# A change to a kernel

A Trainium2 kernel in raw Bass. Each change is traced through the code before it is run; then its result is given, and at the end why.

## The inputs

From the reference program:

~~~python
kernel_name = 'mk_xattn_ffn_d1_seqx_r4_bff9a6'
~~~

The reference program's inputs, by name, type and shape:

~~~text
x: float32 [8, 112, 256]
ctx_1024: float32 [8, 375, 256]
mask_Bx1xSxS2_ff0: float32 [8, 1, 112, 375]
L0_xattn_wo_w: float32 [256, 256]
L0_xattn_wo_b: float32 [256]
L0_ffn_gw: float32 [256, 32]
L0_ffn_gb: float32 [32]
L0_ffn_w1: float32 [32, 256, 128]
L0_ffn_b1: float32 [32, 128]
L0_ffn_w3: float32 [32, 256, 128]
L0_ffn_b3: float32 [32, 128]
L0_ffn_w2: float32 [32, 128, 256]
L0_ffn_b2: float32 [32, 256]
L0_ffn_sw1: float32 [256, 256]
L0_ffn_sb1: float32 [256]
L0_ffn_sw3: float32 [256, 256]
L0_ffn_sb3: float32 [256]
L0_ffn_sw2: float32 [256, 256]
L0_ffn_sb2: float32 [256]
~~~

## The kernel

This version passes the check below. Parts that the changes do not touch are left out, as marked.

~~~python
from contextlib import ExitStack
import concourse.bass as bass
from concourse import mybir
ALU = mybir.AluOpType
ACT = mybir.ActivationFunctionType
AX = mybir.AxisListType
F32 = mybir.dt.float32
F32R = mybir.dt.float32r
U32 = mybir.dt.uint32
I32 = mybir.dt.int32
P = 128
BANK = 512
HEADS = 16
TOPK = 4
KEEP_GROUPS = 4
GROUPS = 8
EPS = 1e-5
NEWTON = 3
BIG = 3.0e38
def xattn_moe_kernel(nc, x, ctx, mask, wo_w, wo_b, gw, gb, w1, b1, w3, b3, w2, b2,
                     sw1, sb1, sw3, sb3, sw2, sb2, out):
    B, S, D = x.shape
    SK = ctx.shape[1]
    SKE = SK + SK % 2
    KT = 3
    KP = SK // KT
    KP_EVEN = KP // 16 * 16
    DH = D // HEADS
    DK = D // P
    E, _, INTER = w1.shape
    VC = 32
    NSH = sw1.shape[1] // INTER
    NE = E + NSH
    GE = E // GROUPS
    T = B * S
    NCH = 2
    CB = B // NCH
    CT = CB * S
    assert KP * KT == SK and INTER == P and DK == 2 and DH == 16 and NSH == 2 and CT <= BANK and B % 2 == 0
    HPQ = 4
    QPB = HEADS // HPQ
    NQ = B * QPB
    RING = 2 * HPQ
    WARM = 2
    POOL_HEADS, ACT_HEADS = (0, 1, 2), (3,)
    BIAS_AT, WO_AT = 3, 5
    PHASES = ((0, B // 2), (B // 2, B))
    PB = B // 2
    ROUTED_AT = (("xT0", 22), ("xT1", 22), ("logit", 23), ("rank", 31))
    EXP_AT = 25
    FIRST_ROWS = 8
    def ring_units():
        units = [("q", 0), ("k0", 0), ("k1", 0)]
        for p in range(NQ + 1):
            if p:
                units += [("prob", HPQ * (p - 1) + j) for j in range(HPQ)]
            units += closing(p)
        return units + [("ctxT", B - 1)]
    def closing(p):
        b, r = p // QPB, p % QPB
        units = []
        if p < NQ and r < 3 and b + 1 < B:
            units.append((("k0", "k1", "q")[r], b + 1))
        if p < NQ and r == 3 and b:
            units.append(("ctxT", b - 1))
        return units + [(kind, 0) for kind, at in ROUTED_AT if at == p]
    UNIT = {u: n for n, u in enumerate(ring_units())}
    PART = P
    NBLK = -(-((TOPK * T + E * (PART - 1)) // PART) * PART // P)
    NWORD = -(-NBLK * P // (4 * PART))
    LIM = -(-T // PART)
    SHARES = (4, 2, 2, 2)
    STEP = 32
    N_ZERO = -(-NBLK // 4)
    DR = D + 8
    TAG = D + TOPK
    xs = nc.dram_tensor("expert_rows", (NBLK * P, DR), F32, kind="Internal").ap()
    ys = nc.dram_tensor("expert_out", (TOPK * T + NBLK * P, D), F32, kind="Internal").ap()
    with ExitStack() as st:
        def sb(name, shape, dt=F32):
            return st.enter_context(nc.sbuf_tensor(name, shape, dt))
        def sem(name):
            return st.enter_context(nc.semaphore(name))
        ps = st.enter_context(nc.psum_tensor("ps", [P, 8, BANK], F32))
# ... lines 85 to 177 left out
        scores = sem("scores")
        masked = sem("masked")
        by_pool = sem("by_pool")
        by_act = sem("by_act")
        valued = sem("valued")
        sums_ok = sem("sums_ok")
        turned = sem("turned")
# ... lines 185 to 212 left out
        S_BANK, T_BANK, SUM_BANK, AUX_BANK = 0, HPQ, HPQ + 2, HPQ + 3
        LOGITS = SUM_BANK
        TT = nc.vector.tensor_tensor
        def over_e(ap, shape):
            return ap.unsqueeze(2).to_broadcast(shape)
        def tables(chained):
            nc.vector.memset(ones_e[:], 1.0)
            chained(nc.vector.memset(over[:, 0:4 * NWORD // LIM + 1, :], 1.0))
            unit = over[:].rearrange("p e l -> p (e l)")[:, 0:4 * NWORD]
            chained(nc.vector.tensor_tensor_scan(count1[:], unit, unit, 0.0, ALU.mult, ALU.add))
            nc.vector.tensor_scalar(copies[:], count1[:, 0:TOPK], -1.0, float(T), ALU.add, ALU.mult)
            chained(nc.vector.tensor_scalar(full[:], count1[:, 0:LIM], -1.0, float(PART), ALU.add, ALU.mult))
        def lower_logits(chained, logits):
            chained(TT(lg[:], logits, gb_sb[:].unsqueeze(1).to_broadcast([S, PB, E]), ALU.add))
            chained(nc.vector.tensor_reduce(lmax[:], lg[:], AX.X, ALU.max))
            TT(lg[:], lg[:], over_e(lmax[:], [S, PB, E]), ALU.subtract).then_inc(lmax_ok, 1)
        def softmax(chained):
            chained(nc.vector.tensor_reduce(esum[:], ex[:], AX.X, ALU.add))
            chained(nc.vector.reciprocal(lmax[:], esum[:]))
            chained(TT(sc[:], ex[:], over_e(lmax[:], [S, PB, E]), ALU.mult))
        def fours():
            return sc[:].rearrange("s b (g f) -> s (b g) f", f=GE)
        def pairs_of_groups(chained):
            TT(pmax[:], fours()[:, :, 0:2], fours()[:, :, 2:4], ALU.max)
            chained(TT(pmin[:], fours()[:, :, 0:2], fours()[:, :, 2:4], ALU.min))
        def group_scores(chained):
            TT(top1[:], pmax[:, :, 0], pmax[:, :, 1], ALU.max)
            TT(lowm[:], pmax[:, :, 0], pmax[:, :, 1], ALU.min)
            chained(TT(highm[:], pmin[:, :, 0], pmin[:, :, 1], ALU.max))
            chained(TT(top2[:], lowm[:], highm[:], ALU.max))
            chained(TT(gs[:].rearrange("s b g -> s (b g)"), top1[:], top2[:], ALU.add))
        def sort_best(chained, f, values):
            lo = PHASES[f][0]
            for b in range(PB):
                ins = nc.vector.max(best[:, lo + b, :], values[:, b, :])
            chained(ins)
        def narrow(tile_, width):
            return tile_[:].rearrange("s b e -> s (b e)")[:, 0:PB * width].rearrange("s (b w) -> s b w", w=width)
        def against_limit(chained, f, values, width, count):
            lo, hi = PHASES[f]
            lim = best[:, lo:hi, count - 1:count].to_broadcast([S, PB, width])
            TT(narrow(above, width), values, lim, ALU.is_gt)
            chained(TT(narrow(equal, width), values, lim, ALU.is_equal))
        def count_equals(chained, width, starts):
            nc.vector.tensor_reduce(n_above[:], narrow(above, width), AX.X, ALU.add)
            chained(nc.vector.tensor_tensor_scan(prefix[:].rearrange("s b e -> s (b e)")[:, 0:PB * width],
                                                 starts[:].rearrange("s b w -> s (b w)"),
                                                 narrow(equal, width).rearrange("s b w -> s (b w)"), 0.0, ALU.mult, ALU.add))
            chained(TT(narrow(prefix, width), narrow(prefix, width), over_e(n_above[:], [S, PB, width]), ALU.add))
        def take(chained, chosen, width, count):
            chained(nc.vector.scalar_tensor_tensor(narrow(equal, width), narrow(prefix, width), float(count),
                                                   narrow(equal, width), ALU.is_le, ALU.mult))
            return TT(chosen, narrow(above, width), narrow(equal, width), ALU.add)
        def kept_scores(chained):
            k4 = keep[:].rearrange("s b g -> s (b g)").unsqueeze(2).to_broadcast([S, PB * GROUPS, GE])
            km4 = keepm[:].rearrange("s b g -> s (b g)").unsqueeze(2).to_broadcast([S, PB * GROUPS, GE])
            m4 = msc[:].rearrange("s b (g f) -> s (b g) f", f=GE)
            chained(nc.vector.tensor_scalar(keepm[:], keep[:], -1.0, None, ALU.add))
            chained(TT(m4, fours(), k4, ALU.mult))
            chained(TT(m4, m4, km4, ALU.add))
        def chosen_weights(f):
            lo, hi = PHASES[f]
            TT(cw[:, lo:hi, 0:E], sc[:], sel[:, lo:hi, :].bitcast(F32), ALU.mult).then_inc(cw_ok, 1)
        def every(ap):
            return ap[0:S].unsqueeze(1).to_broadcast([S, PB, E])
        def first_blocks(chained, counts):
            chained(TT(over[:], counts.unsqueeze(2).to_broadcast([P, E, LIM]),
                       full[:].unsqueeze(1).to_broadcast([P, E, LIM]), ALU.is_gt))
            chained(nc.vector.tensor_reduce(had[:], over[:], AX.X, ALU.add))
            chained(nc.vector.tensor_tensor_scan(ends[:], ones_e[:], had[:], 0.0, ALU.mult, ALU.add))
            chained(nc.vector.tensor_scalar(free[:, 0:1], ends[:, E - 1:E], -1.0, float(NBLK), ALU.mult, ALU.add))
            chained(nc.vector.tensor_scalar(ends[:], ends[:], free[:, 0:1], None, ALU.add))
            chained(TT(shift[:], ends[:], had[:], ALU.subtract))
            chained(nc.vector.tensor_scalar(base1[:], shift[:], float(PART), 1.0, ALU.mult, ALU.add))
        def first_keys(chained, ranks):
            lo, hi = PHASES[0]
            chained(TT(key[:, lo:hi, :], ranks, every(base1[:]), ALU.add))
            chained(TT(key[:, lo:hi, :], key[:, lo:hi, :], sel[:, lo:hi, :].bitcast(F32), ALU.mult))
        def first_state(chained, counts):
            nc.vector.tensor_scalar(held[:], counts, 1.0, None, ALU.add)
            nc.vector.tensor_scalar(tail1[:], shift[:], float(PART), None, ALU.mult)
            chained(nc.vector.scalar_tensor_tensor(room[:], had[:], float(PART), counts, ALU.mult, ALU.subtract))
        def more_blocks(chained, counts):
            chained(nc.vector.scalar_tensor_tensor(base1[:], held[:], -1.0, counts, ALU.add, ALU.add))
            chained(TT(over[:], base1[:].unsqueeze(2).to_broadcast([P, E, LIM]),
                       full[:].unsqueeze(1).to_broadcast([P, E, LIM]), ALU.is_gt))
            chained(nc.vector.tensor_reduce(blocks[:], over[:], AX.X, ALU.add))
            chained(TT(shift[:], blocks[:], had[:], ALU.subtract))
            chained(nc.vector.tensor_tensor_scan(ends[:], ones_e[:], shift[:], 0.0, ALU.mult, ALU.add))
            chained(nc.vector.tensor_scalar(free[:, 1:2], ends[:, E - 1:E], -1.0, free[:, 0:1], ALU.mult, ALU.add))
            chained(nc.vector.tensor_scalar(ends[:], ends[:], free[:, 1:2], None, ALU.add))
            chained(TT(shift[:], ends[:], blocks[:], ALU.subtract))
            nc.vector.scalar_tensor_tensor(base1[:], shift[:], float(PART), held[:], ALU.mult, ALU.add)
            chained(nc.vector.scalar_tensor_tensor(tail1[:], shift[:], -float(PART), tail1[:], ALU.mult, ALU.add))
        def more_keys(chained, ranks):
            lo, hi = PHASES[1]
            chained(TT(msc[:], ranks, every(room[:]), ALU.is_lt))
            TT(msc[:], msc[:], every(tail1[:]), ALU.mult)
            chained(TT(key[:, lo:hi, :], ranks, every(base1[:]), ALU.add))
            chained(TT(key[:, lo:hi, :], key[:, lo:hi, :], msc[:], ALU.add))
            chained(TT(key[:, lo:hi, :], key[:, lo:hi, :], sel[:, lo:hi, :].bitcast(F32), ALU.mult))
        def place(chained, f):
            lo, hi = PHASES[f]
            sort_best(chained, f, key[:, lo:hi, :])
            nc.vector.tensor_scalar(slots[:, lo:hi, :], best[:, lo:hi, 0:TOPK], -1.0, None, ALU.add).then_inc(slots_ok, 1)
            nc.vector.tensor_scalar(normed[:, lo:hi, D:D + TOPK], best[:, lo:hi, 0:TOPK], -1.0, None, ALU.add).then_inc(slots_ok, 1)
        def owners(chained, f):
            chained(nc.vector.tensor_scalar(passed[:], ends[0:4 * NWORD], slot[0:4 * NWORD, 0:1], None, ALU.is_le))
            chained(nc.vector.tensor_reduce(counted_[:], passed[:], AX.X, ALU.add))
            if f == 0:
                chained(nc.vector.scalar_tensor_tensor(owner[:], counted_[:], float(E), counted_[:], ALU.is_lt, ALU.mult))
            else:
                chained(nc.vector.scalar_tensor_tensor(counted_[:], counted_[:], float(E), counted_[:], ALU.is_lt, ALU.mult))
                TT(owner[:], owner[:], counted_[:], ALU.add).then_inc(owner_ok, 1)
        def rank_and_count(f, ranks, counts):
            lo, hi = PHASES[f]
            nc.tensor.matmul(ranks, earlier[:, 0:ranks.shape[0]], sel[:, lo:hi, :].rearrange("s b e -> s (b e)"), start=True, stop=True)
            for b in range(PB - 1):
                ins = nc.tensor.matmul(ranks[:, (b + 1) * E:PB * E].rearrange("s (b e) -> s b e", e=E), ones[:, 0:ranks.shape[0]],
                                       sel[:, lo + b:lo + b + 1, :].to_broadcast([S, PB - 1 - b, E]), start=False,
                                       stop=True, skip_group_check=True)
            ins.then_inc(ranked, 1)
            for b in range(lo, hi):
                ins = nc.tensor.matmul(counts, ones[:], sel[:, b, :], start=(b == lo), stop=(b == hi - 1))
            return ins
        def scatter_rows(pool, r, b):
            pool.indirect_dma_start(xs, bass.IndirectOffsetOnAxis(ap=slots[:, b, r:r + 1], axis=0),
                                    normed[:, b, :], None).then_inc(scattered[r], 16)
        EARLY_ROWS = [(r, b) for r in reversed(range(TOPK)) for b in range(*PHASES[0])]
        def route(pe, b, bank=LOGITS):
            lo = PHASES[b // PB][0]
            for k in range(DK):
                ins = nc.tensor.matmul(ps[0:S, bank, (b - lo) * E:(b - lo + 1) * E], xf[:, k, b * S:(b + 1) * S],
                                       gw_sb[:, k, :], start=(k == 0), stop=(k == DK - 1))
            return ins
        def attention(block, sba):
            x_sb = x2
            wo_raw = xf[:, :, 0:D]
            woT = sba("woT", [P, DK, D])
            wob = sba("wob", [S, D])
            b1r, b3r = xf[0:NE, 0, D:D + P], xf[0:NE, 1, D:D + P]
            ctx_sb = sba("ctx_sb", [KP, 2, KT, D])
            mask_sb = sba("mask_sb", [S, 2, SK])
            vaug = sba("vaug", [KP, 2, KT, HEADS, VC])
            kT = sba("kT", [P, 2, DK, SK])
            qT = sba("qT", [P, 2, DK, 2, S])
            half = sba("half", [P, 2])
            exp_first = sba("exp_first", [P, 1])
            z = sba("z", [S, RING, SK])
            zmax = sba("zmax", [S, RING])
            pT = sba("pT", [KP, RING, KT * S])
            sums = sba("sums", [P, QPB * S])
            rsum = sba("rsum", [S, HEADS])
            att = sba("att", [S, D])
            attT = sba("attT", [P, DK, S])
            prj = sba("prj", [S, D])
            @block.sync
            def _(sp):
                def load_context(b):
                    keys = ctx[b].rearrange("(t p) d -> p t d", p=KP)
                    for rows_ in (slice(0, KP_EVEN), slice(KP_EVEN, KP)):
                        sp.dma_start(ctx_sb[rows_, b % 2], keys[rows_]).then_inc(ctx_in[b % 2], 16)
                def load_mask(b):
                    sp.dma_start(mask_sb[:, b % 2], mask[b, 0]).then_inc(mask_in[b % 2], 16)
                sp.dma_start(x_sb[:, 0, :], x[0]).then_inc(x0_in, 16)
                load_context(0)
                load_mask(0)
                load_context(1)
                sp.dma_start(x_sb[:, 1, :], x[1]).then_inc(x1_in, 16)
                sp.dma_start(x_sb[:, 2:B, :], x[2:B].rearrange("b s d -> s b d")).then_inc(x_in, 16)
                sp.dma_start(b1r[0:NSH, :], sb1.rearrange("(t p) -> t p", p=P)).then_inc(bias_in, 16)
                sp.dma_start(b1r[NSH:NE, :], b1).then_inc(bias_in, 16)
                sp.dma_start(b3r[0:NSH, :], sb3.rearrange("(t p) -> t p", p=P)).then_inc(bias_in, 16)
                sp.dma_start(b3r[NSH:NE, :], b3).then_inc(bias_in, 16)
                sp.dma_start(wo_raw, wo_w.rearrange("(t p) d -> p t d", p=P)).then_inc(wo_in, 16)
                load_mask(1)
                sp.dma_start(wob[:], wo_b.rearrange("(o d) -> o d", o=1).to_broadcast([S, D])).then_inc(const_in, 16)
                sp.dma_start(gw_sb[:], gw.rearrange("(t p) e -> p t e", p=P)).then_inc(const_in, 16)
                sp.dma_start(gb_sb[:], gb.rearrange("(o d) -> o d", o=1).to_broadcast([S, E])).then_inc(const_in, 16)
                sp.wait_ge(b2_zero, 1)
                sp.dma_start(b2a[0:E, :], b2).then_inc(const_in, 16)
                sp.dma_start(b2a[E:E + 1, :], sb2.rearrange("(o d) -> o d", o=1)).then_inc(const_in, 16)
                def load_shared():
                    for which, w in ((0, sw1), (1, sw3)):
                        for k in range(DK):
                            sp.dma_start(sw13[:, k, :, which * INTER:(which + 1) * INTER],
                                         w.rearrange("(k p) (t i) -> k p t i", p=P, i=INTER)[k]).then_inc(shared_in, 16)
                    sp.dma_start(sw2s[:], sw2.rearrange("(t p) d -> p t d", p=P)).then_inc(shared_in, 16)
                def load_weights(n):
                    if n < 2 * DK:
                        which, k = n // DK, n % DK
                        sp.dma_start(w13[:, k, :, which * INTER:(which + 1) * INTER],
                                     (w1, w3)[which].rearrange("e (k p) i -> k p e i", p=P)[k]).then_inc(weights_in, 16)
                    else:
                        half = slice((n - 2 * DK) * E // 2, (n - 2 * DK + 1) * E // 2)
                        sp.dma_start(w2s[:, half, :], w2[half].rearrange("e i d -> i e d")).then_inc(weights_in, 16)
                def clear_rows(n):
                    deep = min(4, NBLK - 4 * n)
                    sp.dma_start(xs[4 * n * P:(4 * n + deep) * P, 0:D].rearrange("(p r) d -> p r d", p=P),
                                 zero[:, 0:deep * D].rearrange("p (r d) -> p r d", d=D)).then_inc(xs_zero, 16)
                load_shared()
                sp.wait_ge(zero_ok, 1)
                sp.wait_ge(empty_ok, 3)
                sp.dma_start(xs.rearrange("(j p) d -> p j d", p=P)[:, :, D:DR], empty[:]).then_inc(xs_zero, 16)
                for b in range(2, B):
                    sp.wait_ge(ring_full, UNIT["k1", b - 2] + 1)
                    sp.wait_ge(values_ok, b - 1)
                    load_context(b)
                    sp.wait_ge(masked, HEADS * (b - 1))
                    load_mask(b)
                    load_weights(b - 2)
                    for n in range(N_ZERO * (b - 2) // (B - 2), N_ZERO * (b - 1) // (B - 2)):
                        clear_rows(n)
            @block.gpsimd
            def _(pool):
                pool.memset(ident[:], 0.0).then_inc(ident_zero, 1)
                pool.wait_ge(ident_zero, 1)
                pool.affine_select(out=ident[:], in_=ident[:], compare_op=ALU.not_equal, fill=1.0, base=0,
                                   pattern=[[-1, P]], channel_multiplier=1).then_inc(ident_ok, 1)
                pool.memset(b2a[:], 0.0).then_inc(b2_zero, 1)
                pool.memset(zero[:], 0.0).then_inc(zero_ok, 1)
                pool.iota(slot_i[:], [[P, NBLK]], base=0, channel_multiplier=1).then_inc(places, 1)
                pool.iota(tag_i[:], [[S, B]], base=0, channel_multiplier=1).then_inc(places, 1)
                pool.memset(normed[:, :, D:DR], 0.0).then_inc(places, 1)
                pool.memset(empty[:], -1.0).then_inc(empty_ok, 1)
                pool.wait_ge(places, 3)
                pool.tensor_copy(slot[:], slot_i[:]).then_inc(places, 1)
                pool.tensor_copy(normed[:, :, TAG], tag_i[:]).then_inc(tags_ok, 1)
                pool.wait_ge(places, 4)
                pool.wait_ge(empty_ok, 1)
                pool.tensor_copy(empty[:, :, 0], slot[:]).then_inc(empty_ok, 1)
                pool.tensor_scalar(empty[:, :, TOPK], slot[:], float(TOPK * T), None, ALU.add).then_inc(empty_ok, 1)
                pool.memset(vaug[:], 0.0).then_inc(values_zero, 1)
                pool.wait_ge(values_zero, 1)
                pool.memset(vaug[:, :, :, :, DH:DH + 1].rearrange("p a t h c -> p (a t h) c"), 1.0).then_inc(ones_ok, 1)
                pool.wait_ge(ones_ok, 1)
                def values(b):
                    pool.wait_ge(ctx_in[b % 2], 32 * (b // 2 + 1))
                    if b >= 2:
                        pool.wait_ge(valued, QPB * (b - 1))
                    pool.tensor_copy(vaug[:, b % 2, :, :, 0:DH],
                                     ctx_sb[:, b % 2].rearrange("p t (h c) -> p t h c", c=DH)).then_inc(values_ok, 1)
                def routing_constants():
                    ones1 = above[:].rearrange("s b e -> s (b e)")
                    earlier1 = equal[:].rearrange("s b e -> s (b e)")
                    pool.memset(restart[:], 1.0).then_inc(const_ok, 1)
                    pool.memset(restart_g[:], 1.0).then_inc(const_ok, 1)
                    pool.memset(cw[:], 1.0).then_inc(const_ok, 1)
                    pool.memset(ones1, 1.0).then_inc(ones_ok2, 1)
                    pool.wait_ge(const_ok, 3)
                    pool.memset(restart[:, :, 0:1], 0.0).then_inc(const_ok, 1)
                    pool.memset(restart_g[:, :, 0:1], 0.0).then_inc(const_ok, 1)
                    pool.wait_ge(ones_ok2, 1)
                    pool.affine_select(out=earlier1, in_=ones1, compare_op=ALU.is_gt, fill=0.0, base=0,
                                       pattern=[[1, P]], channel_multiplier=-1).then_inc(ones_ok2, 1)
                    pool.tensor_copy(ones[:], ones1).then_inc(ones_ok2, 1)
                    pool.wait_ge(ones_ok2, 3)
                    pool.tensor_copy(earlier[:], earlier1).then_inc(ones_ok2, 1)
                for p in range(NQ):
                    for j in POOL_HEADS:
                        n = HPQ * p + j
                        pool.wait_ge(masked, n + 1)
                        pool.tensor_scalar(z[:, n % RING, :], z[:, n % RING, :], -1.0, zmax[:, n % RING:n % RING + 1],
                                           ALU.mult, ALU.add).then_inc(by_pool, 1)
                    if p == 0:
                        values(0)
                    elif p % QPB == 2 and p // QPB + 1 < B:
                        values(p // QPB + 1)
                    elif p == QPB + 1:
                        routing_constants()
                pool.wait_ge(slots_ok, 2)
                pool.wait_ge(xs_zero, 16 * (N_ZERO + 1))
                for r, b in EARLY_ROWS[:FIRST_ROWS]:
                    scatter_rows(pool, r, b)
            @block.tensor
            def _(pe):
                def warm(n, bank=SUM_BANK):
                    for _ in range(n):
                        nc.tensor.matmul(ps[:, bank, :].rearrange("p (r c) -> p r c", c=P), ident[:],
                                         ident[:].unsqueeze(1).to_broadcast([P, BANK // P, P]), start=True, stop=True)
                def bank_of(unit):
                    n = UNIT[unit]
                    if n >= 2:
                        pe.wait_ge(ring_read, n - 1)
                    return ps[:, T_BANK + n % 2, :]
                def turn_keys(b, t):
                    bank = bank_of((f"k{t}", b))
                    if t == 0:
                        pe.wait_ge(ctx_in[b % 2], 32 * (b // 2 + 1))
                    for c in range(KT):
                        ins = nc.tensor.transpose(bank[:, c * KP:(c + 1) * KP], ctx_sb[:, b % 2, c, t * P:(t + 1) * P],
                                                  ident[0:KP, 0:KP])
                    ins.then_inc(ring_full, 1)
                def turn_queries(b):
                    bank = bank_of(("q", b))
                    pe.wait_ge(q_ok, b + 1)
                    for t in range(DK):
                        ins = nc.tensor.transpose(bank[:, t * S:(t + 1) * S], normed[:, b, t * P:(t + 1) * P],
                                                  ident[0:S, 0:S])
                    ins.then_inc(ring_full, 1)
                def turn_att(b):
                    bank = bank_of(("ctxT", b))
                    pe.wait_ge(att_ok, 2 * b + 2)
                    for k in range(DK):
                        ins = nc.tensor.transpose(bank[:, k * S:(k + 1) * S], att[:, k * P:(k + 1) * P], ident[0:S, 0:S])
                    ins.then_inc(ring_full, 1)
# ... lines 519 to 529 left out
                def turn_normed(k):
                    bank = bank_of((f"xT{k}", 0))
                    pe.wait_ge(xn_ok, PB)
                    for b in range(PB):
                        ins = nc.tensor.transpose(bank[:, b * S:(b + 1) * S], normed[:, b, k * P:(k + 1) * P], ident[0:S, 0:S])
                    ins.then_inc(ring_full, 1)
                def first_logits():
                    unit = ("logit", 0)
                    bank_of(unit)
                    pe.wait_ge(ring_read, UNIT["xT1", 0] + 1)
                    for b in range(PB):
                        ins = route(pe, b, T_BANK + UNIT[unit] % 2)
                    ins.then_inc(ring_full, 1)
                def first_ranks():
                    bank = bank_of(("rank", 0))
                    pe.wait_ge(ones_ok2, 4)
                    pe.wait_ge(sel_ok, 1)
                    rank_and_count(0, bank[:, 0:PB * E], bank[:, PB * E:(PB + 1) * E]).then_inc(ring_full, 1)
# ... lines 548 to 573 left out
                def value(p):
# ... lines 575 to 580 left out
                    for c in range(KT):
                        for j in range(HPQ):
                            h = 8 * (g // 2) + 2 * j + g % 2
                            ins = nc.tensor.matmul(ps[32 * j:32 * j + VC, SUM_BANK, g * S:(g + 1) * S],
                                                   vaug[:, b % 2, c, h, :],
                                                   pT[:, (HPQ * p + j) % RING, c * S:(c + 1) * S],
                                                   start=(c == 0), stop=(c == KT - 1))
                    ins.then_inc(valued, 1)
                def turn_sums(b):
                    pe.wait_ge(sums_ok, b + 1)
# ... lines 591 to 597 left out
                def project(b):
                    pe.wait_ge(ring_read, UNIT["ctxT", b] + 1)
                    pe.wait_ge(att_ok, 2 * b + 2)
                    for k in range(DK):
                        ins = nc.tensor.matmul(ps[0:S, AUX_BANK, 0:D], attT[:, k, :], woT[:, k, :],
                                               start=(k == 0), stop=(k == DK - 1))
                    ins.then_inc(projected, 1)
# ... lines 605 to 608 left out
                turn_keys(0, 1)
                for p in range(NQ + 2):
                    if p < NQ:
                        score(p)
                    if p == 0:
# ... lines 614 to 630 left out
                    for j in range(HPQ):
                        if 0 <= p - 1 < NQ:
                            turn_prob(HPQ * (p - 1) + j)
                        if j == 1 and p >= 2:
                            value(p - 2)
                    close(p)
                pe.wait_ge(masked, HPQ * NQ)
                warm(2, S_BANK)
                turn_sums(B - 1)
# ... lines 640 to 650 left out
                for b in range(PB, B - 1):
                    route(pe, b)
            @block.scalar
            def _(act):
                def copy_keys(b, t):
                    n = UNIT[f"k{t}", b]
                    act.wait_ge(ring_full, n + 1)
                    nc.scalar.copy(kT[:, b % 2, t, :], ps[:, T_BANK + n % 2, 0:SK]).then_inc(ring_read, 1)
                def copy_queries(b):
                    n = UNIT["q", b]
                    act.wait_ge(ring_full, n + 1)
                    for par in range(2):
                        ins = nc.scalar.activation(qT[:, b % 2, :, par, :],
                                                   ps[:, T_BANK + n % 2, 0:DK * S].rearrange("p (t s) -> p t s", t=DK),
                                                   ACT.Copy, scale=half[:, par:par + 1])
                    ins.then_inc(ring_read, 1)
                def copy_att(b):
                    n = UNIT["ctxT", b]
                    act.wait_ge(ring_full, n + 1)
                    nc.scalar.copy(attT[:].rearrange("p k s -> p (k s)"),
                                   ps[:, T_BANK + n % 2, 0:DK * S]).then_inc(ring_read, 1)
                def copy_sums(b):
                    act.wait_ge(valued, QPB * (b + 1))
                    nc.scalar.copy(sums[:], ps[:, SUM_BANK, 0:QPB * S]).then_inc(sums_ok, 1)
                def copy_normed(k):
                    n = UNIT[f"xT{k}", 0]
                    act.wait_ge(ring_full, n + 1)
                    nc.scalar.copy(xf[:, k, 0:CT], ps[:, T_BANK + n % 2, 0:CT]).then_inc(ring_read, 1)
                def copy_logits():
                    n = UNIT["logit", 0]
                    act.wait_ge(ring_full, n + 1)
                    nc.scalar.copy(lg[:].rearrange("s b e -> s (b e)"), ps[0:S, T_BANK + n % 2, 0:PB * E]).then_inc(ring_read, 1)
                def copy_ranks():
                    n = UNIT["rank", 0]
                    act.wait_ge(ring_full, n + 1)
                    nc.scalar.copy(ranks1[:], ps[:, T_BANK + n % 2, 0:(PB + 1) * E]).then_inc(ring_read, 1)
                def weigh(n):
                    at = UNIT["prob", n]
                    act.wait_ge(ring_full, at + 1)
                    nc.scalar.activation(pT[:, n % RING, :], ps[0:KP, T_BANK + at % 2, 0:KT * S],
                                         ACT.Exp).then_inc(ring_read, 1)
                def roots(lo, hi, turn):
                    act.wait_ge(var_ok, turn)
                    nc.scalar.activation(std[:, lo:hi], veps[:, lo:hi], ACT.Sqrt).then_inc(std_ok, 1)
                roots(0, 1, 1)
                def lower(p):
                    for j in ACT_HEADS:
                        n = HPQ * p + j
                        act.wait_ge(masked, n + 1)
                        nc.scalar.activation(z[:, n % RING, :], z[:, n % RING, :], ACT.Identity, scale=-1.0,
                                             bias=zmax[:, n % RING:n % RING + 1]).then_inc(by_act, 1)
                act.wait_ge(half_ok, 2)
                nc.scalar.activation(exp_first[:], half[:, 0:1], ACT.Exp)
                copy_queries(0)
                copy_keys(0, 0)
                copy_keys(0, 1)
                for p in range(NQ + 1):
                    for j in range(HPQ):
                        if p:
# ... lines 710 to 715 left out
                    for kind, b in closing(p):
# ... lines 717 to 726 left out
                        else:
                            copy_keys(b, int(kind[1]))
                    if p < NQ:
                        lower(p)
                copy_sums(B - 1)
# ... lines 732 to 736 left out
                roots(B - 1, B, 3)
            @block.vector
            def _(dve):
                made = {"n": 0}
                def then_wait(ins):
                    made["n"] += 1
                    ins.then_inc(dve_step, 1)
                    dve.wait_ge(dve_step, made["n"])
                def gather(lo, hi, src):
                    for b in range(lo, hi):
                        ins = nc.vector.bn_stats(stats[:, b, :], src[:, b, :])
                    then_wait(ins)
                def aggregate(lo, hi):
                    for b in range(lo, hi):
                        ins = nc.vector.bn_aggr(mv[:, b, :], stats[:, b, :])
                    then_wait(ins)
                def newton(lo, hi):
                    v, y, t = veps[:, lo:hi], rstd[:, lo:hi], newton_t[:, lo:hi]
                    then_wait(nc.vector.tensor_scalar(v, mv[:, lo:hi, 1], EPS, None, ALU.add))
                    then_wait(nc.vector.tensor_scalar(y.bitcast(I32), v.bitcast(I32), -0.5, float(0x5F3759DF), ALU.mult, ALU.add))
                    for _ in range(NEWTON):
                        then_wait(nc.vector.scalar_tensor_tensor(t, y, -0.5, y, ALU.mult, ALU.mult))
                        then_wait(nc.vector.tensor_tensor(t, t, v, ALU.mult))
                        then_wait(nc.vector.scalar_tensor_tensor(y, t, 1.5, y, ALU.add, ALU.mult))
                def variances(lo, hi):
                    aggregate(lo, hi)
                    nc.vector.tensor_scalar(veps[:, lo:hi], mv[:, lo:hi, 1], EPS, None, ALU.add).then_inc(var_ok, 1)
                def inverses(lo, hi, turn):
                    dve.wait_ge(std_ok, turn)
                    then_wait(nc.vector.reciprocal(rstd[:, lo:hi], std[:, lo:hi]))
                def normalise(b, src, done):
                    nc.vector.tensor_scalar(normed[:, b, 0:D], src[:, b, :], mv[:, b, 0:1], rstd[:, b:b + 1],
                                            ALU.subtract, ALU.mult).then_inc(done, 1)
# ... lines 770 to 790 left out
                def residual(b):
                    if b == 0:
                        dve.wait_ge(const_in, 16 * 5)
                    dve.wait_ge(projected, b + 1)
                    nc.vector.tensor_tensor(prj[:], ps[0:S, AUX_BANK, 0:D], wob[:], ALU.add).then_inc(prj_ok, 1)
                    dve.wait_ge(prj_ok, b + 1)
                    then_wait(nc.vector.scalar_tensor_tensor(x2[:, b, :], prj[:], 0.0, x_sb[:, b, :], ALU.max, ALU.add))
                    then_wait(nc.vector.bn_stats(stats[:, b, :], x2[:, b, :]))
                dve.wait_ge(ident_ok, 1)
                for par in range(2):
                    nc.vector.tensor_reduce(half[:, par:par + 1],
                                            ident[:].rearrange("p (j o c) -> p o j c", o=2, c=DH)[:, par], AX.XY,
                                            ALU.add).then_inc(half_ok, 1)
# ... lines 804 to 807 left out
                normalise(0, x_sb, q_ok)
                for p in range(NQ + 1):
                    if p < NQ:
                        mask_and_max(p)
                    if p == 0:
# ... lines 813 to 832 left out
                    if p == WO_AT:
                        dve.wait_ge(bias_T, 2)
                        nc.vector.tensor_copy(woT[:].rearrange("p k d -> p (k d)"), ps[:, AUX_BANK, :]).then_inc(wo_copied, 1)
                    if p % QPB == 2 and p > QPB:
                        divide(p // QPB - 1)
# ... lines 838 to 890 left out
        scale_in = sem("scale_in")
# ... lines 892 to 904 left out
        up_done = sem("up_done")
        biased = sem("biased")
        silued = sem("silued")
        h_ok = sem("h_ok")
        h_turned = sem("h_turned")
        hT_ok = sem("hT_ok")
        down_done = sem("down_done")
        y_ok = sem("y_ok")
        marks_in = sem("marks_in")
        to_ok = sem("to_ok")
        y_sent = [sem(f"y_sent{q}") for q in range(4)]
        gates_ok = sem("gates_ok")
        diag_ok = sem("diag_ok")
        added = sem("added")
        moved = sem("moved")
        rows_in = [[sem(f"rows_in{r}_{c}") for c in range(SHARES[r])] for r in range(TOPK)]
        summed = sem("summed")
        out_sent = sem("out_sent")
        def experts(block, sbe):
            b13 = sbe("b13", [P, E, 2 * INTER])
            mine = sbe("mine", [S, B, E])
            gate = sbe("gate", [S, B, TOPK])
            pack = sbe("pack", [4 * NWORD, NWORD])
            word_i = sbe("word_i", [1, NWORD], I32)
            places5 = sbe("places5", [P, 4])
            hs = sbe("hs", [P, NSH, T])
            marks = sbe("marks", [P, NBLK, DR - D])
            own_copy = sbe("own_copy", [P, NBLK, TOPK])
            copy_no = sbe("copy_no", [P, NBLK])
            to = sbe("to", [P, NBLK], U32)
            xg = sbe("xg", [P, 4, D])
            xgT = sbe("xgT", [P, 4, DK, P])
            hb = sbe("hb", [P, 2, 2 * INTER])
            sg = sbe("sg", [P, 2, INTER])
            hh = sbe("hh", [P, 2, INTER])
            BY_DVE, BY_PE = range(0, B // 2), range(B // 2, B)
            diag = xf[0:S].rearrange("p k c -> p (k c)").rearrange("p (n s) -> p n s", s=S)
            y_sb = hs[:].rearrange("p t c -> p (t c)")[:, 0:4 * D].rearrange("p (q d) -> p q d", d=D)
            hT = hs[:].rearrange("p t c -> p (t c)")[:, 4 * D:4 * (D + P)].rearrange("p (q d) -> p q d", d=P)
            rows = b13[0:S]
            sil = xg[:].rearrange("p q d -> p (q d)")[:, 0:2 * CT].rearrange("p (u c) -> p u c", u=2)
            cwT = xgT[0:NE].rearrange("p q k s -> p (q k s)")[:, 0:T]
            def owner_of(words, n):
                return (words[n // 4] >> (5 * (n % 4))) & (E - 1)
            MARKS_AT, TO_AT = 6, 5
            GATES_AT = 10
            DIAG_AT = GATES_AT + 3 * TOPK + 1
            def next_rows(j):
                if j < TOPK - 2:
                    return range(j + 1, j + 2)
                if j == TOPK - 2:
                    return range(j + 1, j + 3)
                return range(j + 2, min(j + 3, NBLK))
            T_BANKS, U_BANKS, H_BANK, Y_BANKS = (4, 5), (6, 7), 0, (2, 3)
            @block.sync
            def _(sp):
                sp.dma_start(b13[:, :, 0:INTER], b1.rearrange("(o e) i -> o e i", o=1).to_broadcast([P, E, INTER])).then_inc(scale_in, 16)
                sp.dma_start(b13[:, :, INTER:2 * INTER], b3.rearrange("(o e) i -> o e i", o=1).to_broadcast([P, E, INTER])).then_inc(scale_in, 16)
                def load(j):
                    if j >= 4:
                        sp.wait_ge(xg_turned, j - 3)
                    sp.dma_start(xg[:, j % 4, :], xs[P * j:P * (j + 1), 0:D]).then_inc(xg_in[j % 4], 16)
                sp.wait_ge(hs_ok, 2 * NSH)
                for j in range(NBLK):
                    if j < TOPK:
                        sp.wait_ge(scattered[TOPK - 1 - j], 16 * B)
                    load(j)
                    if j == MARKS_AT:
                        sp.dma_start(marks[:], xs.rearrange("(j p) d -> p j d", p=P)[:, :, D:DR]).then_inc(marks_in, 16)
                for r in reversed(range(TOPK)):
                    for q in range(4):
                        sp.wait_ge(y_sent[q], 16 * len(range(q, NBLK - r, 4)))
                    wide = B // SHARES[r]
                    for c in range(SHARES[r]):
                        sp.dma_start(rows[:, r * B + c * wide:r * B + (c + 1) * wide, :],
                                     ys[r * T + c * wide * S:r * T + (c + 1) * wide * S, :].rearrange("(b s) d -> s b d", s=S)
                                     ).then_inc(rows_in[r][c], 16)
                for b in range(B):
                    if b in BY_DVE:
                        sp.wait_ge(summed, (TOPK - 1) * len(BY_DVE) + b + 1)
                    else:
                        sp.wait_ge(moved, b - BY_PE.start + 1)
                    sp.dma_start(out[b], x2[:, b, :]).then_inc(out_sent, 16)
                sp.wait_ge(out_sent, 16 * B)
            @block.gpsimd
            def _(pool):
                for r, b in EARLY_ROWS[FIRST_ROWS:]:
                    scatter_rows(pool, r, b)
                pool.wait_ge(slots_ok, 4)
                for r in reversed(range(TOPK)):
                    for b in range(*PHASES[1]):
                        scatter_rows(pool, r, b)
                pool.wait_ge(to_ok, 1)
                for j in range(NBLK):
                    pool.wait_ge(y_ok, j + 1)
                    pool.indirect_dma_start(ys, bass.IndirectOffsetOnAxis(ap=to[:, j:j + 1], axis=0),
                                            y_sb[:, j % 4, :], None).then_inc(y_sent[j % 4], 16)
            @block.tensor
            def _(pe):
                b = B - 1
                pe.wait_ge(xn_ok, B)
                for k in range(DK):
                    ins = nc.tensor.transpose(ps[:, 5, k * S:(k + 1) * S], normed[:, b, k * P:(k + 1) * P], ident[0:S, 0:S])
                ins.then_inc(xT_full, 1)
                pe.wait_ge(xf_by_act, 3)
                route(pe, b).then_inc(logits_ok, 1)
                def shared_up(u):
                    t, c = u // NCH, u % NCH
                    for which, full_, read in ((0, h1_full, silu_ok), (1, h3_full, hs_ok)):
                        if u >= 2:
                            pe.wait_ge(read, u - 1)
                        for k in range(DK):
                            ins = nc.tensor.matmul(ps[:, 2 * (u % 2) + which, 0:CT],
                                                   sw13[:, k, t, which * INTER:(which + 1) * INTER],
                                                   xf[:, k, c * CT:(c + 1) * CT], start=(k == 0), stop=(k == DK - 1))
                        ins.then_inc(full_, 1)
# ... lines 1021 to 1044 left out
                def turn_rows(j):
                    pe.wait_ge(xg_in[j % 4], 16 * (j // 4 + 1))
                    if j >= 2:
                        pe.wait_ge(xgT_ok, j - 1)
                    for k in range(DK):
                        ins = nc.tensor.transpose(ps[:, T_BANKS[j % 2], k * P:(k + 1) * P], xg[:, j % 4, k * P:(k + 1) * P], ident[:])
                    ins.then_inc(xg_turned, 1)
# ... lines 1052 to 1060 left out
                def turn_h(j):
                    pe.wait_ge(h_ok, j + 1)
                    if j >= 2:
                        pe.wait_ge(hT_ok, j - 1)
                    nc.tensor.transpose(ps[:, H_BANK + j % 2, 0:P], hh[:, j % 2, :], ident[:]).then_inc(h_turned, 1)
                def down(j):
                    pe.wait_ge(hT_ok, j + 1)
                    if j >= 2:
                        pe.wait_ge(y_ok, j - 1)
                    nc.tensor.matmul(ps[:, Y_BANKS[j % 2], 0:D], hT[:, j % 4, :],
                                     w2s[:, bass.ds(owner_of(words, j), 1), :].rearrange("p o c -> p (o c)"),
                                     start=True, stop=True).then_inc(down_done, 1)
# ... lines 1073 to 1089 left out
                def fill(n):
                    for _ in range(n):
                        nc.tensor.matmul(ps[:, H_BANK, :].rearrange("p (r c) -> p r c", c=P), ident[:],
                                         ident[:].unsqueeze(1).to_broadcast([P, BANK // P, P]), start=True, stop=True)
# ... lines 1094 to 1100 left out
                for r in reversed(range(TOPK)):
# ... lines 1102 to 1105 left out
                    if r > 0:
                        fill(1)
            @block.scalar
            def _(act):
                act.wait_ge(xT_full, 3)
                nc.scalar.copy(xf[:, :, (B - 1) * S:B * S], ps[:, 5, 0:DK * S].rearrange("p (k s) -> p k s", k=DK)).then_inc(xf_by_act, 1)
                act.wait_ge(lmax_ok, 2)
                nc.scalar.activation(ex[:], lg[:], ACT.Exp).then_inc(probs_ok, 1)
                for u in range(2 * NSH):
                    act.wait_ge(h1_full, u + 1)
                    if u >= 2:
                        act.wait_ge(hs_ok, u - 1)
                    nc.scalar.activation(sil[:, u % 2, :], ps[:, 2 * (u % 2), 0:CT], ACT.Silu,
                                         bias=b1T[:, u // NCH:u // NCH + 1]).then_inc(silu_ok, 1)
                for c in range(NCH):
                    act.wait_ge(cw_turned, c + 1)
                    nc.scalar.copy(cwT[:, c * CT:(c + 1) * CT], ps[0:NE, (4, 7)[c], 0:CT]).then_inc(cwT_ok, 1)
                def copy_rows(j):
                    act.wait_ge(xg_turned, j + 1)
                    nc.scalar.copy(xgT[:, j % 4].rearrange("p k s -> p (k s)"), ps[:, T_BANKS[j % 2], 0:D]).then_inc(xgT_ok, 1)
                def turn_weights(n):
                    act.wait_ge(gates_ok, n % TOPK + 1)
                    nc.scalar.activation(diag[:, n, :], ident[0:S, 0:S], ACT.Copy,
                                         scale=gate[:, BY_PE.start + n // TOPK, n % TOPK:n % TOPK + 1]).then_inc(diag_ok, 1)
                def silu(j):
                    act.wait_ge(biased, j + 1)
                    nc.scalar.activation(sg[:, j % 2, :], hb[:, j % 2, 0:INTER], ACT.Silu).then_inc(silued, 1)
                copy_rows(0)
                for j in range(NBLK + 1):
                    if j >= 1:
                        act.wait_ge(h_turned, j)
                        nc.scalar.copy(hT[:, (j - 1) % 4, :], ps[:, H_BANK + (j - 1) % 2, 0:P]).then_inc(hT_ok, 1)
                    if j < TOPK - 1:
                        silu(j)
                    for n in next_rows(j):
                        copy_rows(n)
                    if TOPK - 1 <= j < NBLK:
                        silu(j)
                    if DIAG_AT <= j < DIAG_AT + len(BY_PE) * TOPK:
                        turn_weights(j - DIAG_AT)
                for b in BY_PE:
                    act.wait_ge(added, len(BY_PE) * (TOPK - 1) + b - BY_PE.start + 1)
                    nc.scalar.copy(x2[:, b, :], ps[0:S, b, 0:D]).then_inc(moved, 1)
            @block.vector
            def _(dve):
                steps = {"n": 0}
                def chained(ins):
                    steps["n"] += 1
                    ins.then_inc(gate_step, 1)
                    dve.wait_ge(gate_step, steps["n"])
                def shared_h(u):
                    t, c = u // NCH, u % NCH
                    dve.wait_ge(h3_full, u + 1)
                    dve.wait_ge(silu_ok, u + 1)
                    nc.vector.scalar_tensor_tensor(hs[:, t, c * CT:(c + 1) * CT], ps[:, 2 * (u % 2) + 1, 0:CT], b3T[:, t:t + 1],
                                                   sil[:, u % 2, :], ALU.add, ALU.mult).then_inc(hs_ok, 1)
# ... lines 1162 to 1188 left out
                more_blocks(chained, ps[:, 6, 0:E])
                more_keys(chained, ps[0:S, 5, 0:PB * E].rearrange("s (b e) -> s b e", e=E))
                place(chained, 1)
                owners(chained, 1)
                shared_h(2)
                shared_h(3)
                dve.wait_ge(words_full, 1)
                nc.vector.tensor_copy(word_i[:], ps[0:1, 6, P:P + NWORD]).then_inc(table_ok, 1)
                dve.wait_ge(table_ok, 1)
                words = [dve.value_load(word_i[0:1, n:n + 1], min_val=0, max_val=E ** 4 - 1) for n in range(NWORD)]
                for b in range(B):
                    dve.wait_ge(shared_done, 2 * (b // 2) + 2)
                    TT(x2[:, b, :], ps[0:S, b // 2, (b % 2) * D:(b % 2 + 1) * D], x2[:, b, :], ALU.add).then_inc(acc_ok, 1)
                def copy_y(j):
                    dve.wait_ge(down_done, j + 1)
                    if j >= 4:
                        dve.wait_ge(y_sent[j % 4], 16 * (j // 4))
                    nc.vector.tensor_copy(y_sb[:, j % 4, :], ps[:, Y_BANKS[j % 2], 0:D]).then_inc(y_ok, 1)
                def weigh_copies(n):
                    r = n // 3
                    if n % 3 == 0:
                        chained(TT(mine[:], key[:], best[:, :, r:r + 1].to_broadcast([S, B, E]), ALU.is_equal))
                    elif n % 3 == 1:
                        chained(TT(mine[:], mine[:], cw[:, :, 0:E], ALU.mult))
                    else:
                        nc.vector.tensor_reduce(gate[:, :, r], mine[:], AX.X, ALU.add).then_inc(gates_ok, 1)
                def results_go():
                    dve.wait_ge(marks_in, 16)
                    chained(TT(own_copy[:], marks[:, :, 0:TOPK], over_e(slot[:], [P, NBLK, TOPK]), ALU.is_equal))
                    chained(TT(own_copy[:], own_copy[:], copies[:].unsqueeze(1).to_broadcast([P, NBLK, TOPK]), ALU.mult))
                    chained(nc.vector.tensor_reduce(copy_no[:], own_copy[:], AX.X, ALU.add))
                    TT(to[:], copy_no[:], marks[:, :, TOPK], ALU.add).then_inc(to_ok, 1)
                dve.wait_ge(scale_in, 16 * 2)
                for j in range(NBLK + 3):
                    if j == TO_AT:
                        results_go()
                    if GATES_AT <= j < GATES_AT + 3 * TOPK:
                        weigh_copies(j - GATES_AT)
                    if j < NBLK:
                        dve.wait_ge(up_done, j + 1)
                        TT(hb[:, j % 2, :], ps[:, U_BANKS[j % 2], 0:2 * INTER],
                           b13[:, bass.ds(owner_of(words, j), 1), :].rearrange("p o c -> p (o c)"), ALU.add).then_inc(biased, 1)
                    if j >= 3:
                        copy_y(j - 3)
                    if j < NBLK:
                        dve.wait_ge(silued, j + 1)
                        TT(hh[:, j % 2, :], hb[:, j % 2, INTER:2 * INTER], sg[:, j % 2, :], ALU.mult).then_inc(h_ok, 1)
                dve.wait_ge(acc_ok, B)
                dve.wait_ge(gates_ok, TOPK)
                for n, r in enumerate(reversed(range(TOPK))):
                    for b in BY_DVE:
                        dve.wait_ge(rows_in[r][b * SHARES[r] // B], 16)
                        if n:
                            dve.wait_ge(summed, (n - 1) * len(BY_DVE) + b + 1)
                        nc.vector.scalar_tensor_tensor(x2[:, b, :], rows[:, r * B + b, :], gate[:, b, r:r + 1],
                                                       x2[:, b, :], ALU.mult, ALU.add).then_inc(summed, 1)
        with ExitStack() as own_tiles:
            attention(own_tiles.enter_context(nc.Block()), lambda n, s, d=F32: own_tiles.enter_context(nc.sbuf_tensor(n, s, d)))
        with ExitStack() as own_tiles:
            experts(own_tiles.enter_context(nc.Block()), lambda n, s, d=F32: own_tiles.enter_context(nc.sbuf_tensor(n, s, d)))
_INS = ["x", "ctx_1024", "mask_Bx1xSxS2_ff0", "L0_xattn_wo_w", "L0_xattn_wo_b", "L0_ffn_gw", "L0_ffn_gb",
        "L0_ffn_w1", "L0_ffn_b1", "L0_ffn_w3", "L0_ffn_b3", "L0_ffn_w2", "L0_ffn_b2", "L0_ffn_sw1",
        "L0_ffn_sb1", "L0_ffn_sw3", "L0_ffn_sb3", "L0_ffn_sw2", "L0_ffn_sb2"]
def kernel(**inputs):
    import numpy as _np
    import concourse.bacc as _bacc
    from concourse import mybir as _mybir
    from concourse.bass_utils import run_bass_kernel_spmd as _run
    nc = _bacc.Bacc("TRN2", target_bir_lowering=False, num_devices=1)
    arrays, args = {}, []
    for name in _INS:
        a = _np.ascontiguousarray(inputs[name])
        arrays[f"in_{name}"] = a
        args.append(nc.dram_tensor(f"in_{name}", a.shape, _mybir.dt.from_np(a.dtype), kind="ExternalInput").ap())
    shape = inputs["x"].shape
    args.append(nc.dram_tensor("out_x", shape, _mybir.dt.float32, kind="ExternalOutput").ap())
    xattn_moe_kernel(nc, *args)
    r = _run(nc, [arrays], core_ids=[0])
    return r.results[0]["out_x"]
~~~

## The check

Each version is built for the chip and then run in the instruction-level simulator with its race detector on. The run must end, and the outputs must be finite and agree with the reference within bounds. A version can fail by a data race, a semaphore race, a deadlock, NaN or inf, wrong values, a read of memory that it has not written, or a refusal by the build. The simulator fills memory that was never written with NaN and refuses most reads of bytes that still belong to an earlier tile.

## Change 1, to the kernel above

~~~diff
--- before.py
+++ after.py
@@ -348,16 +348,12 @@
         def attention(block, sba):
             x_sb = x2
             wo_raw = xf[:, :, 0:D]
-            woT = sba("woT", [P, DK, D])
-            wob = sba("wob", [S, D])
             b1r, b3r = xf[0:NE, 0, D:D + P], xf[0:NE, 1, D:D + P]
             ctx_sb = sba("ctx_sb", [KP, 2, KT, D])
             mask_sb = sba("mask_sb", [S, 2, SK])
             vaug = sba("vaug", [KP, 2, KT, HEADS, VC])
             kT = sba("kT", [P, 2, DK, SK])
             qT = sba("qT", [P, 2, DK, 2, S])
-            half = sba("half", [P, 2])
-            exp_first = sba("exp_first", [P, 1])
             z = sba("z", [S, RING, SK])
             zmax = sba("zmax", [S, RING])
             pT = sba("pT", [KP, RING, KT * S])
@@ -366,6 +362,10 @@
             att = sba("att", [S, D])
             attT = sba("attT", [P, DK, S])
             prj = sba("prj", [S, D])
+            woT = sba("woT", [P, DK, D])
+            wob = sba("wob", [S, D])
+            half = sba("half", [P, 2])
+            exp_first = sba("exp_first", [P, 1])
             @block.sync
             def _(sp):
                 def load_context(b):
@@ -958,6 +958,7 @@
             T_BANKS, U_BANKS, H_BANK, Y_BANKS = (4, 5), (6, 7), 0, (2, 3)
             @block.sync
             def _(sp):
+                sp.wait_ge(valued, NQ)
                 sp.dma_start(b13[:, :, 0:INTER], b1.rearrange("(o e) i -> o e i", o=1).to_broadcast([P, E, INTER])).then_inc(scale_in, 16)
                 sp.dma_start(b13[:, :, INTER:2 * INTER], b3.rearrange("(o e) i -> o e i", o=1).to_broadcast([P, E, INTER])).then_inc(scale_in, 16)
                 def load(j):
@@ -1242,10 +1243,11 @@
                             dve.wait_ge(summed, (n - 1) * len(BY_DVE) + b + 1)
                         nc.vector.scalar_tensor_tensor(x2[:, b, :], rows[:, r * B + b, :], gate[:, b, r:r + 1],
                                                        x2[:, b, :], ALU.mult, ALU.add).then_inc(summed, 1)
+        block = st.enter_context(nc.Block())
         with ExitStack() as own_tiles:
-            attention(own_tiles.enter_context(nc.Block()), lambda n, s, d=F32: own_tiles.enter_context(nc.sbuf_tensor(n, s, d)))
+            attention(block, lambda n, s, d=F32: own_tiles.enter_context(nc.sbuf_tensor(n, s, d)))
         with ExitStack() as own_tiles:
-            experts(own_tiles.enter_context(nc.Block()), lambda n, s, d=F32: own_tiles.enter_context(nc.sbuf_tensor(n, s, d)))
+            experts(block, lambda n, s, d=F32: own_tiles.enter_context(nc.sbuf_tensor(n, s, d)))
 _INS = ["x", "ctx_1024", "mask_Bx1xSxS2_ff0", "L0_xattn_wo_w", "L0_xattn_wo_b", "L0_ffn_gw", "L0_ffn_gb",
         "L0_ffn_w1", "L0_ffn_b1", "L0_ffn_w3", "L0_ffn_b3", "L0_ffn_w2", "L0_ffn_b2", "L0_ffn_sw1",
         "L0_ffn_sb1", "L0_ffn_sw3", "L0_ffn_sb3", "L0_ffn_sw2", "L0_ffn_sb2"]
~~~

### Trace

1. The diff, in order.
- Tile order: `woT`, `wob`, `half`, `exp_first` go from early in the attention stack to its end. Shapes and names stay; only addresses move.
- SP in `experts`: `sp.wait_ge(valued, NQ)` is added before the two `b13` loads (`scale_in`).
- Bottom: two `nc.Block()` become one `block` on `st`. The join of engines between `attention` and `experts` goes. The tile stacks still close in turn, so `experts` tiles reuse attention addresses.

2. Sizes. `owner_of` masks with E-1 over 5 bits, so E=32. Output banks `ps[0:S, b, 0:D]` reach b=B-1 and the units reach p=31, so B=8, NQ=32. CT=4S<=512, and the `y_sb` plus `hT` views need 1536 <= 16S, so 96<=S<=128.
- `b13` = 32\*256\*4 = 32768 bytes.
- Attention from its base: ctx_sb 6144, mask_sb 8SK, vaug 12288, kT 16SK, qT 32S, z 32SK, zmax 32, pT 96S. `sums` starts at no less than 18464+56SK+128S, at least 30752+56SK. Past 32768 needs SK>=36, and KP_EVEN is nonzero only for KP>=16, SK>=48.
- So `b13` covers at most ctx_sb to pT. At the old place, `woT`, `wob`, `half` would lie under it.

3. Does `valued >= 32` cover every reader of those tiles? PE issues `ins.then_inc(valued, 1)` once per `value(p-2)`, p=2..33, with value(0) first, value(15) midway and value(31) at p=33. Only that last trip gives 32. The last `turn_prob` is at p=32, and `score(31)` is earlier. Matmuls complete in program order, so PE reads of ctx_sb, kT, qT, z, vaug and pT are over.
- Other engines: Pool `values(7)` reads ctx_sb and feeds batch 7. DVE reads mask_sb before `masked`. Pool and ACT read z and zmax before `by_pool` and `by_act`. ACT writes pT. The bodies of `score`, `turn_prob` and `value` are partly left out; the passing data flow needs these results before value(31).
- Old DMA writes to ctx_sb and mask_sb were consumed before that count. The new DMA is ordered.

4. Can the added wait hang SP? Before it SP waits at most for `masked` 16\*6=96+, `ring_full` and `values_ok` of batches up to 5; all weight loads and row clears are issued already. Nothing before value(31) needs `scale_in`; DVE asks for it only in the expert loop. No cycle.

5. PE without the join. Its first experts wait is `pe.wait_ge(xn_ok, B)`. The eighth normalisation follows `residual(7)` on DVE, which waits `projected` 8 and two `then_wait`s. So att, attT, prj, wob and woT are finished with before any experts PE output. Bank 5: `project(7)` waited for `ring_read` of ctxT 7, so ACT has emptied the ring. Banks 0-3: scores were read before `masked` 128, which PE waited for before `warm(2, S_BANK)`.

6. ACT. Does it write too soon? It waits `xT_full` 3, whose third step follows PE's `xn_ok` wait. `sil` lies in xg, over old pT or sums, and waits `h1_full`; `cwT` in xgT, over old sums to prj, waits `cw_turned`; `sg` waits `biased`. All follow step 5.

7. DVE. The opening experts lines (1162 to 1188) are left out; they may fill `pack` and `places5`, which lie over old z or pT. DVE gets there in its own order, after `residual(7)` waited `projected` 8, which PE counts after value(31) and `turn_sums(7)`. Any such write follows the last PE read. `hs` also waits `h3_full`. `exp_first` was written by ACT before `copy_queries(0)`, so it is long over.

8. Pool. The remaining early scatters follow `slots_ok` 2 and `xs_zero` on the same queue. They read batches 0..3 of `normed` and `slots`; DVE's phase 1 `place` writes batches 4..7. The phase 1 scatters wait `slots_ok` 4. Pool writes no experts tile.

9. SP later. xg loads wait `hs_ok` 4 and `scattered`; marks follows at j=6. Both are behind step 5, so the pT, sums and att bytes are free.

10. PE tail: `route(pe, b)` for b=4..6 fills bank 6. Does anything in experts touch it early? The phase 1 logits need PE's own route(7) and `logits_ok`. `shared_in` and `weights_in` waits are not in the printed lines.

11. Semaphores: `gate_step` counts from 0 in experts as before, `scale_in` still 32, and `valued` has PE as sole incrementer. No wait changes meaning.

12. Builder: each engine decorator is now used twice on one `block`, and tiles are freed inside it. Bodies would be appended per engine; the Trainium skill does not say. Peak space is unchanged: same tiles, new order.

13. No fault followed. The riskiest new access is the `b13` DMA over z and pT, closed by `sp.wait_ge(valued, NQ)` with `woT`, `wob` and `half` moved out of reach; `pe.wait_ge(xn_ok, B)` and, for DVE's opening writes, its wait for `projected` 8 close the rest. Residual risk is the reused Block and the unseen DVE lines. The forecast is a pass.

Verdict before the run: it passes the check (chance of passing: 80 in 100).

### Result

The version passed the check. It also gave the right result on a Trainium2 chip.

## Why change 1 passed

A near version failed with a data race:

~~~text
RaceCondition: Single-core race (core 0)
WRITE(b13) without proper synchronization with prior op READ(kT) which is PE instruction #756, but this WRITE is only synchronized with PE instructions through #721. The current op is SDMA packets on HWDGE queue of SP (qSPDynamicHW) engines 0,1,2,3,4,5,6,7,8,9,10,11,12,13,14,15 (#61 on engine 0).
Prior Instruction I-1495 :  PE Matmult wait:S[masked]>=96 out=[dt.float32@ps_set:[[4096, 112], [1, 375]]] in=[dt.float32@kT_set:[[1500, 32], [1, 375]], dt.float32@qT_set:[[896, 32], [1, 112]]] start_tensor_calc=True stop_tensor_calc=True tile_size=(32, 128) tile_position=(0, 0)  update:S[scores]++1
[cut]
~~~

From that version to this one:

~~~diff
--- before.py
+++ after.py
@@ -349,6 +349,4 @@
             x_sb = x2
             wo_raw = xf[:, :, 0:D]
-            woT = sba("woT", [P, DK, D])
-            wob = sba("wob", [S, D])
             b1r, b3r = xf[0:NE, 0, D:D + P], xf[0:NE, 1, D:D + P]
             ctx_sb = sba("ctx_sb", [KP, 2, KT, D])
@@ -357,6 +355,4 @@
             kT = sba("kT", [P, 2, DK, SK])
             qT = sba("qT", [P, 2, DK, 2, S])
-            half = sba("half", [P, 2])
-            exp_first = sba("exp_first", [P, 1])
             z = sba("z", [S, RING, SK])
             zmax = sba("zmax", [S, RING])
@@ -367,4 +363,8 @@
             attT = sba("attT", [P, DK, S])
             prj = sba("prj", [S, D])
+            woT = sba("woT", [P, DK, D])
+            wob = sba("wob", [S, D])
+            half = sba("half", [P, 2])
+            exp_first = sba("exp_first", [P, 1])
             @block.sync
             def _(sp):
@@ -959,4 +959,5 @@
             @block.sync
             def _(sp):
+                sp.wait_ge(valued, NQ)
                 sp.dma_start(b13[:, :, 0:INTER], b1.rearrange("(o e) i -> o e i", o=1).to_broadcast([P, E, INTER])).then_inc(scale_in, 16)
                 sp.dma_start(b13[:, :, INTER:2 * INTER], b3.rearrange("(o e) i -> o e i", o=1).to_broadcast([P, E, INTER])).then_inc(scale_in, 16)
~~~

Both phases share one `block`, so no join of engines separates SP's first `b13` load from attention. The message gives SK=375 and S=112. `b13` takes 32768 bytes from the base of the stack. In the passing order ctx_sb to qT take 31040 and z reaches 43040, so the DMA lands on ctx_sb, mask_sb, vaug, kT, qT and the start of z. In the near order woT and wob come first, so it lands on them, ctx_sb, mask_sb, vaug, kT and part of qT.

The near version lacked `sp.wait_ge(valued, NQ)`. SP's last attention waits, such as `masked` 96, left the DMA ordered only through PE #721, while a score matmul, #756, still read kT: the reported race. In the passing version `valued` reaches 32 only at value(31), on PE after every score and prob transpose. By the skill page matmuls start and complete in program order, and the other engines' uses of the covered tiles feed that value.

That wait says nothing about `project(7)` or `residual(7)`, which read woT and wob later. In the near order those tiles' first 3072 bytes lie under `b13`; the wait alone would likely leave a race there (not run). Moved to the end, they start at 58624, past the experts' 56896. The deciding rule, from code and message: with no join between the phases, reused SBUF bytes need a wait or an explicit drain covering every engine instruction that read or wrote them before. The race detector and chip runs both passed.

The trace in hindsight. The forecast was right. Step 3 decided it: `valued` 32 implies every PE read of the covered tiles is over; step 2 gave the other half, the moved tiles.

Step 2's "At the old place, `woT`, `wob`, `half` would lie under it" is false for half: it starts at 3072+31040=34112, past 32768. Step 6's "`cwT` in xgT, over old sums to prj" is false: xgT spans 48704 to 52800, inside pT (43072 to 53824). Step 13's "the `b13` DMA over z and pT" is false for pT.

Steps 3, 5 and 7 leaned partly on left-out lines, step 12 on builder behaviour. The pass settles that one `block` accepts both sets of bodies and that the unseen DVE lines do not race in the simulator.

To carry over. When the join between two phases that reuse SBUF is removed, lay out both stacks in bytes, and for each first write of the new phase find a wait or an explicit drain that covers the last readers and writers of every old tile beneath it; tiles used after that point must lie outside the written range, or a later wait or drain must be used.
